# A change to a kernel

A Trainium2 kernel in raw Bass. Each change is traced through the code before it is run; then its result is given, and at the end why.

## The inputs

From the reference program:

~~~python
kernel_name = 'mk_flamingo_gated_d2_seqx_r4_995c9c'
~~~

The reference program's inputs, by name, type and shape:

~~~text
x: float32 [8, 256, 512]
ctx_2048: float32 [8, 256, 512]
g_xattn: float32 [2]
g_ffn: float32 [2]
L0_xattn_ssm_kernel: float32 [32, 512]
L0_xattn_D: float32 [32]
L0_ffn_w1: float32 [2048, 512]
L0_ffn_b1: float32 [2048]
L0_ffn_w2: float32 [512, 2048]
L0_ffn_b2: float32 [512]
L1_xattn_theta_w: float32 [128, 256]
L1_xattn_theta_b: float32 [128]
L1_xattn_phi_w: float32 [128, 256]
L1_xattn_phi_b: float32 [128]
L1_xattn_g_w: float32 [128, 256]
L1_xattn_g_b: float32 [128]
L1_xattn_ln_gamma: float32 [128, 512]
L1_xattn_ln_beta: float32 [128, 512]
L1_xattn_out_w: float32 [256, 128]
L1_xattn_out_b: float32 [256]
L1_ffn_w1: float32 [2048, 512]
L1_ffn_g1: float32 [512]
L1_ffn_w2: float32 [2048, 512]
L1_ffn_g2: float32 [512]
L1_ffn_w3: float32 [512, 2048]
L1_ffn_g3: float32 [2048]
~~~

## The kernel

This version passes the check below. Parts that the changes do not touch are left out, as marked.

~~~python
from contextlib import ExitStack, contextmanager
import concourse.bass as bass
from concourse import mybir
F32 = mybir.dt.float32
BF16 = mybir.dt.bfloat16
I16 = mybir.dt.int16
ALU = mybir.AluOpType
ACT = mybir.ActivationFunctionType
AX = mybir.AxisListType.X
RED = bass.bass_isa.ReduceOp
ds = bass.ds
P = 128
# ... lines 13 to 17 left out
class Steps:
    def __init__(self, eng, sem):
        self.eng, self.sem, self.base, self.k = eng, sem, 0, 0
    def done(self, ins):
        ins.then_inc(self.sem, 1)
        self.k += 1
    def wait(self):
        self.eng.wait_ge(self.sem, self.base + self.k)
    @contextmanager
    def loop(self, times, per):
        outer, before = self.base, self.k
        with self.eng.Fori(0, times) as i:
            self.base, self.k = outer + before + i * per, 0
            yield i
            assert self.k == per, (self.k, per)
        self.base, self.k = outer, before + times * per
def flamingo_gated_block(nc, x_d, ctx_d, g_xattn_d, g_ffn_d, ssm_d, D_d, fw1_d, fb1_d, fw2_d, fb2_d,
                         theta_w_d, theta_b_d, phi_w_d, phi_b_d, g_w_d, g_b_d, gamma_d, beta_d,
                         out_w_d, out_b_d, bw1_d, bg1_d, bw2_d, bg2_d, bw3_d, bg3_d, out_d):
    NB, DM, L = x_d.shape
    HEADS = ssm_d.shape[0]
    HD = DM // HEADS
    FF = fw1_d.shape[0]
    NT = NB * DM // P
    TB = DM // P
    LB = L // P
    FT = FF // P
    G = 4
    NG = NT // G
    HT = P // HD
    LAT = theta_w_d.shape[0]
    ROWS = LB * NB
    PAIRS = HD * 4 + HD // 2
    NPAD = P
    KLEN = NPAD + L
# ... lines 53 to 56 left out
    with ExitStack() as ctx:
        def sb(name, shape, dt=F32):
            return ctx.enter_context(nc.sbuf_tensor(name, shape, dt))
        def sem(name):
            return ctx.enter_context(nc.semaphore(name))
        KB = 256
        arena = sb("arena", [P, 176 * KB])
        def cut(kib, words, dt=F32):
            a = arena[:, int(kib * KB):int(kib * KB) + words]
            return a if dt == F32 else a.bitcast(dt)
        turn = sb("turn", [P, 16 * KB])
        x_res = cut(0, NT * L).rearrange("p (t l) -> p t l", t=NT)
        ctxT = cut(32, ROWS * DM).rearrange("p (r c) -> p r c", r=ROWS)
# ... lines 70 to 76 stand in the diff
        at += 2 * ROWS * 12 * 4 / 1024
        qdup = cut(at, 2 * ROWS * 16).rearrange("p (s r i) -> p s r i", s=2, r=ROWS)
        at += 2 * ROWS * 16 * 4 / 1024
        assert at <= 130
        hid = cut(0, NG * FT * L).rearrange("p (q f n) -> p q f n", q=NG, f=FT)
        order2 = [(q + 2) % NG for q in range(NG)]
        gated = cut(96, P)
# ... lines 84 to 86 left out
        fw1T = cut(144, 4096, BF16).rearrange("p (k f) -> p k f", k=LB)
# ... lines 88 to 109 left out
        hqi = cut(96, 1024, I16)
        hqb = cut(100, 1024, BF16)
        hqT = cut(104, 1024, BF16).rearrange("p (f n) -> p f n", f=FT)
        g12 = cut(164, 2 * L).rearrange("p (j n) -> p j n", j=2)
# ... lines 114 to 120 stand in the diff
        w2i = turn[:, 2048:3072].bitcast(I16)
        w2b = turn[:, 3072:4096].bitcast(BF16)
        hqi2 = turn[:, 0:2048].bitcast(I16).rearrange("p (s n) -> p s n", s=2)
        tmp2 = turn[:, 2048:2048 + 2 * L].rearrange("p (s n) -> p s n", s=2)
        tmp3 = tmp2
        identf = sb("identf", [P, P])
        identb = sb("identb", [P, P], BF16)
        mean_w = sb("mean_w", [P, P])
        mhalf = sb("mhalf", [P, G])
        eps_ln = sb("eps_ln", [P, G])
# ... lines 131 to 138 stand in the diff
        iw1 = sb("iw1", [P, FT])
        sw2 = sb("sw2", [P, LB])
        iw2 = sb("iw2", [P, LB])
# ... lines 142 to 145 left out
        mv2 = sb("mv2", [P, 2, G, 2])
        ve = sb("ve", [P, G])
        rstd2 = sb("rstd2", [P, 2, G])
# ... lines 149 to 164 left out
        gamma = late[:, 1024:1536]
        beta = late[:, 1536:2048]
# ... lines 167 to 173 stand in the diff
        asum = sb("asum", [P, 3, FT // 2])
        scol = sb("scol", [P, 3])
        smean = sb("smean", [P, 3])
        inv_s = sb("inv_s", [P, 3])
# ... lines 178 to 183 left out
        ps = ctx.enter_context(nc.psum_tensor("ps", [P, 8, 512], F32))
# ... lines 185 to 195 stand in the diff
        bsum_ready bsum_all binv_ready bw_in bw_ready btot_ready ath_ready
# ... lines 197 to 200 left out
        sil_done h_done sq_done r5_ready hg_done qs3_ready hqi3_ready hqb_ready hT_tr hT_out dn_done fin_done
# ... lines 202 to 208 stand in the diff
        toep_in = [sem(f"toep_in{s}") for s in range(2)]
        x_in = [sem(f"x_in{g}") for g in range(NG)]
        c_in = [sem(f"c_in{g}") for g in range(NG)]
        block = ctx.enter_context(nc.Block())
# ... lines 213 to 274 stand in the diff
                x1_made(sp, G * g + G - 2)
                x1_made(sp, G * g + G - 1)
                rows = slice(t, t + TB * (G - 1) + 1, TB)
                sp.dma_start(x1_d[:, rows, :], x_res[:, rows, :]).then_inc(S["x1_saved"], 16)
            sp.wait_ge(S["x1_saved"], 16 * NG)
            for c in range(1, LB):
                if c == 1:
                    sp.wait_ge(S["xqb_ready"], NG)
                else:
                    sp.wait_ge(S["w2_used"], c - 1)
                sp.dma_start(raw2[c % 2], w2c[c]).then_inc(w2_in[c % 2], 16)
            for g in range(NG):
# ... lines 287 to 289 left out
                sp.dma_start(x_res[:, G * g:G * g + G, :], x1_d[:, G * g:G * g + G, :]).then_inc(x1_back[g], 16)
# ... lines 291 to 304 left out
            def turned(dst, w, n):
                rows = tern_d[w].rearrange("(f k) -> f k", k=L if w < 2 else FF)
                src = rows[n * L:(n + 1) * L, :] if w < 2 else rows[:, n * L:(n + 1) * L]
                sp.dma_start_transpose(dst.bitcast(I16), src).then_inc(S["bw_in"], 16)
# ... lines 309 to 315 left out
            sp.dma_start(g3, bcast_rows(bg3_d, FF)).then_inc(S["gs_in"], 16)
            sp.dma_start(g12[:, 0, :], bcast_rows(bg1_d, L)).then_inc(S["gs_in"], 16)
            sp.dma_start(g12[:, 1, :], bcast_rows(bg2_d, L)).then_inc(S["gs_in"], 16)
            with sp.Fori(0, NT) as t:
                sp.wait_ge(S["fin_done"], t + 2)
                sp.dma_start(out_rows[:, ds(t, 1), :], x_res[:, ds(t, 1), :]).then_inc(S["stored"], 16)
            sp.wait_ge(S["stored"], 16 * NT)
        @block.gpsimd
# ... lines 324 to 330 stand in the diff
            pool.memset(mhalf[:, :], -0.5).then_inc(S["consts_set"], 1)
            pool.memset(eps_ln[:, :], LN_EPS).then_inc(S["consts_set"], 1)
            pool.memset(neg1[:, :], -1.0).then_inc(S["consts_set"], 1)
            for n, value in ((1, 1.0), (2, RMS_EPS)):
                pool.memset(rms_w[:, n:n + 1], value).then_inc(S["consts_set"], 1)
# ... lines 336 to 340 left out
            def rsqrt(dst, var, eps, tmp, ready):
                n = dst.shape[1]
                po.done(pool.tensor_tensor(tmp, var, eps[:, 0:n], ALU.add))
                po.wait()
                pool.tensor_tensor(dst, tmp, mhalf[:, 0:n], ALU.pow).then_inc(ready, 1)
            def norm_scales(g, ready, stats, used):
                u = g % 2
                pool.wait_ge(stats, G * g + G)
                po.done(pool.tensor_tensor(ve[:, :], mv2[:, u, :, 1], eps_ln[:, :], ALU.add))
                if g >= 1:
                    pool.wait_ge(ready, g)
                if g >= 2:
                    pool.wait_ge(used, G * (g - 1))
                po.done(pool.tensor_tensor(nmean[:, :], mv2[:, u, :, 0], neg1[:, :], ALU.mult))
                po.wait()
# ... lines 356 to 370 stand in the diff
                dst = kv[:, u].rearrange("p b (r n) -> p (b r) n", n=PAIRS)
                a = cdup[:, u, :, 0:8].unsqueeze(2).to_broadcast([P, ROWS, 4, 8])
                shifted = bass.AP(cdup.tensor, cdup[:, u].offset, [list(cdup.ap[0]), [12, ROWS], [1, 4], [1, 8]])
                pool.tensor_tensor(dst[:, :, 0:32].rearrange("p r (d i) -> p r d i", d=4), a, shifted, ALU.mult)
                pool.tensor_tensor(dst[:, :, 32:36], cdup[:, u, :, 0:4], cdup[:, u, :, 4:8],
                                   ALU.mult).then_inc(S["kv_ready"], 1)
            def add_halves(h, u):
                pool.wait_ge(S["prod_done"], h + 3)
                x = half[u]
                po.done(pool.tensor_tensor(x[:, :, 0:16], x[:, :, 0:16], x[:, :, 16:32], ALU.add))
# ... lines 381 to 389 stand in the diff
                for u in range(2):
                    add_halves(2 * i + u, u)
                    pairs(2 * i + u + 3, 1 - u)
            add_halves(HEADS - 4, 0)
            pairs(HEADS - 1, 1)
            for h in range(HEADS - 3, HEADS):
# ... lines 396 to 402 stand in the diff
                        pool.wait_ge(S["x1_out"], n + 1)
                        pool.tensor_tensor(x_res[:, order1[n], :], tmp1[:, pool_adds.index(n), :], x_res[:, order1[n], :],
                                           ALU.add).then_inc(S["x1_pool"], 1)
                norm_scales(g, S["rs1"], S["st1"], S["xn1_ready"])
            pool.wait_ge(S["amax_ready"], 1)
            pool.partition_all_reduce(amg[:, 0:1], am1[:, 0:1], P, RED.max).then_inc(S["amax_all"], 1)
            pool.wait_ge(S["xq_tr"], NG)
            for c in range(LB):
                pool.wait_ge(S["w2_used"], c + 1)
                if c >= 1:
                    pool.wait_ge(S["w2T_made"], c)
                pool.tensor_scalar(w2b, w2i, 1.0, 0.0, ALU.mult, ALU.add).then_inc(S["w2b_ready"], 1)
# ... lines 415 to 474 left out
        def _(act):
            ac = Steps(act, S["act_steps"])
            act.nop().then_inc(S["gelu_done"], 4)
            def normalise_tile(dst, t, n, ready):
# ... lines 479 to 570 stand in the diff
                dst = tmp1[:, pool_adds.index(n), :] if n in pool_adds else x_res[:, order1[n], :]
                act.activation(dst, ps[:, n % 8, :], ACT.Copy,
                               accum_out=row_sum[:, n:n + 1] if n < G else None).then_inc(S["x1_out"], 1)
            def first_stats():
# ... lines 575 to 577 left out
                for j in range(G):
                    ac.done(act.activation(junk1[:, j, :], x_res[:, order1[j], :], ACT.Square, bias=neg_mean[:, j:j + 1],
                                           accum_out=sq_sum[:, j:j + 1]))
                act.activation(mv2[:, 0, :, 0], neg_mean[:, :], ACT.Copy, scale=-1.0)
                ac.wait()
                act.activation(mv2[:, 0, :, 1], sq_sum[:, :], ACT.Copy, scale=1.0 / L).then_inc(S["st1"], G)
# ... lines 584 to 586 left out
                normalise_tile(xn1[:, order1[n], :], order1[n], n, S["xn1_ready"])
# ... lines 588 to 597 left out
            def quant_x(g):
# ... lines 599 to 601 left out
                act.activation(wqi[:, g % 2, 0:tiles * L], xn1[:, G * g:G * g + tiles, :].rearrange("p t l -> p (t l)"),
                               ACT.Copy, scale=isx[:, 0:1]).then_inc(S["xqi_ready"], 1)
            def gelu(r, q, tiles):
                for f in tiles:
                    act.wait_ge(S["mm1_done"], FT * r + f + 1)
# ... lines 607 to 613 stand in the diff
            first, second = range(FT // 2), range(FT // 2, FT)
# ... lines 615 to 618 left out
            def w2_quant(c):
                act.wait_ge(S["w2_scaled"], c + 1)
                if c >= 1:
                    act.wait_ge(S["w2b_ready"], c)
                act.activation(w2i, raw2[c % 2], ACT.Copy, scale=iw2[:, c:c + 1]).then_inc(S["w2_used"], 1)
            gelu(1, 3, range(12))
            act.wait_ge(S["xq_tr"], NG)
            w2_quant(0)
            gelu(1, 3, range(12, FT))
            act.wait_ge(S["x1_saved"], 16 * NG)
# ... lines 629 to 672 left out
            def exps(b, p):
                for k in range(4):
                    act.wait_ge(S["mx_ready"], 4 * b + k + 1)
                    act.activation(prob[:, p, k, :], ps[:, 3 + k, :], ACT.Exp, bias=nmx[:, k:k + 1],
                                   accum_out=rsum[:, k:k + 1]).then_inc(S["exp_done"], 1)
# ... lines 678 to 716 left out
            def silu(t, s, c):
                act.wait_ge(S["upa_done"], 4 * t + c + 1)
                act.activation(sil[:, c, :], ps[:, 3 + c % 2, :], ACT.Silu,
                               scale=q4[:, 11 + 2 * s:12 + 2 * s]).then_inc(S["sil_done"], 1)
            def h_quant(t, s):
                act.wait_ge(S["qs3_ready"], t + 1)
                for n in range(2):
                    act.activation(hqi[:, n * FF // 2:(n + 1) * FF // 2], hg[:, s, n * FF // 2:(n + 1) * FF // 2], ACT.Copy,
                                   scale=q4[:, 24:25]).then_inc(S["hqi3_ready"], 1)
# ... lines 726 to 730 left out
            def h_squares(t, s, n):
# ... lines 732 to 734 left out
                act.activation(junk[:, sl], hh[:, s, sl], ACT.Square, scale=FF ** -0.5,
                               accum_out=q4[:, 16 + n:17 + n]).then_inc(S["sq_done"], 1)
# ... lines 737 to 762 left out
        def _(pe):
            pe.nop().then_inc(S["y_ready"], 2)
            pe.wait_ge(S["consts_set"], 8)
            def weight_T(up, src, dst):
                for n in range(16):
                    kk, j = n // 4, n % 4
# ... lines 769 to 794 stand in the diff
                    if u % 2 == 0:
                        pe.wait_ge(toep_in[u // 2], 16 * i + 16)
                    pe.wait_ge(S["kv_ready"], h + 3)
                    pe.wait_ge(S["prod_done"], h + 1)
# ... lines 799 to 805 stand in the diff
                four_heads(i)
            pe.wait_ge(S["bsum_ready"], 1)
            pe.wait_ge(S["prod_done"], HEADS // 2 + 1)
            pe.matmul(ps[:, 0, NB * PAIRS:NB * PAIRS + 3], mean_w[:, :], scol[:, :], start=True, stop=True).then_inc(S["bsum_all"], 1)
# ... lines 810 to 821 stand in the diff
                    pe.wait_ge(S["o_done"], HEADS + 2)
# ... lines 823 to 827 left out
                for l in range(LB):
                    src = qT[:, l * NB + b, half * P:(half + 1) * P]
# ... lines 830 to 832 left out
            def rows_T(g):
# ... lines 834 to 836 left out
                dst = bank_bf(4 + 2 * (g % 2), 2)
# ... lines 838 to 840 left out
            def mm1(r, tiles):
                pe.wait_ge(S["xq_out"], r + 1)
                for f in tiles:
                    pe.wait_ge(S["gelu_done"], FT * r + f + 1)
                    for k in range(LB):
                        last = pe.matmul(ps[:, f % 4, :], fw1T[:, k, f * P:(f + 1) * P], xqT[:, k, ds(L * r, L)],
                                         start=(k == 0), stop=(k == LB - 1))
# ... lines 848 to 853 stand in the diff
            rows_T(3)
            mm1(1, range(FT // 2, FT))
            def w2_T(c, s):
                pe.wait_ge(S["w2b_ready"], c + 1)
                pe.wait_ge(S["w2T_out"], c + 1)
                weight_T(False, w2b, bank_bf(4 + 2 * s, 2)).then_inc(S["w2T_made"], 1)
            pe.wait_ge(S["xq_out"], NG)
# ... lines 861 to 866 left out
            pe.wait_ge(S["gelu_done"], NG * FT + 4)
# ... lines 868 to 1034 left out
        def _(v):
# ... lines 1036 to 1045 left out
            def stats(tiles, g, ready, used, made=None):
# ... lines 1047 to 1055 left out
                for j in range(len(tiles)):
                    v.bn_aggr(mv2[:, u, j, :], bn2[:, u, j, :]).then_inc(ready, 1)
            def q_copy(t):
# ... lines 1059 to 1102 stand in the diff
                pd, qd = prod[u], qdup[:, u]
                y = ps[:, 4 * u:4 * u + 4, 0:NB * PAIRS].rearrange("p l (b n) -> p l b n", n=PAIRS)
                v.wait_ge(S["y_ready"], h + 3)
                v.wait_ge(S["qd_ready"], h + 1)
                dv.done(v.tensor_tensor(spread(pd[:, :, 1:], [[32, ROWS], [9, 3], [1, 8]]), y[:, :, :, 8:32],
                                        spread(qd, [[16, ROWS], [0, 3], [1, 8]]), ALU.mult))
                v.tensor_tensor(spread(pd, [[32, ROWS], [9, 4]]), y[:, :, :, 32:36],
                                spread(qd[:, :, 4:], [[16, ROWS], [1, 4]]), ALU.mult)
                v.tensor_tensor(pd[:, :, 28:32], y[:, :, :, 32:36], spread(qd, [[16, ROWS], [1, 4]]), ALU.mult)
                dv.wait()
                dv.done(v.tensor_tensor(y[:, :, :, 0:32], y[:, :, :, 0:32],
                                        spread(qd, [[16, ROWS], [1, 4], [1, 8]]), ALU.mult))
# ... lines 1115 to 1127 stand in the diff
            dv.wait()
            dv.done(v.tensor_scalar(inv_s[:, :], smean[:, :], QUANT_EPS, None, ALU.add))
# ... lines 1130 to 1138 stand in the diff
                    dv.done(v.tensor_reduce(amax[:, n:n + 1], xn1[:, order1[n], :], AX, ALU.max, apply_absolute_value=True))
            for g in range(1, NG):
                stats([x_res[:, order1[G * g + j], :] for j in range(G)], g, S["st1"], S["rs1"],
# ... lines 1142 to 1193 left out
                v.tensor_copy(*w2T_place(c)).then_inc(S["w2T_out"], 1)
# ... lines 1195 to 1201 left out
            for n in range(7):
# ... lines 1203 to 1206 left out
                if n == 3:
                    dv.wait()
                    v.wait_ge(S["w2_scaled"], LB)
# ... lines 1210 to 1214 left out
            for f in range(G):
                v.wait_ge(S["gelu_done"], NG * FT - G + f + 1 + 4)
# ... lines 1217 to 1225 left out
            v.tensor_copy(hq[:, 0, 2:4, :].rearrange("p f n -> p (f n)"), hqi2[:, 0, 2 * L:4 * L])
# ... lines 1227 to 1233 stand in the diff
                for c in range(0 if q else 1, 4):
# ... lines 1235 to 1239 left out
            def to_residual(k):
                t = G * order2[k // G] + k % G
                v.wait_ge(S["xb_added"], k + 1)
                v.tensor_tensor(x_res[:, t, :], tmp2[:, k % 2, :], x_res[:, t, :], ALU.add).then_inc(S["x2_done"], 1)
# ... lines 1244 to 1318 left out
            def attn_end(b):
                for o in range(2):
                    row = ds(2 * b + o, 1)
# ... lines 1322 to 1489 left out
~~~

## The check

Each version is built for the chip and then run in the instruction-level simulator with its race detector on. The run must end, and the outputs must be finite and agree with the reference within bounds. A version can fail by a data race, a semaphore race, a deadlock, NaN or inf, wrong values, a read of memory that it has not written, or a refusal by the build. The simulator fills memory that was never written with NaN and refuses most reads of bytes that still belong to an earlier tile.

## Change 1, to the kernel above

~~~diff
--- before.py
+++ after.py
@@ -70,7 +70,6 @@
         xn1 = cut(32, NT * L).rearrange("p (t l) -> p t l", t=NT)
         qT = cut(64, ROWS * DM).rearrange("p (r c) -> p r c", r=ROWS)
         ctx_nat = cut(96, NT * L).rearrange("p (t l) -> p t l", t=NT)
-        raw = [cut(160, 2048), cut(168, 2048), cut(112, 2048), cut(120, 2048)]
         kv = cut(96, 2 * LB * NB * PAIRS).rearrange("p (s b n) -> p s b n", s=2, b=LB)
         at = 96 + 2 * LB * NB * PAIRS * 4 / 1024
         cdup = cut(at, 2 * ROWS * 12).rearrange("p (s r i) -> p s r i", s=2, r=ROWS)
@@ -114,7 +113,7 @@
         g3 = cut(168, 2048)
         wqi = turn[:, 0:2048].bitcast(I16).rearrange("p (s n) -> p s n", s=2)
         wqb = turn[:, 2048:4096].bitcast(BF16).rearrange("p (s n) -> p s n", s=2)
-        x0 = turn[:, 0:4 * L].rearrange("p (s l) -> p s l", s=4)
+        x0 = turn[:, 0:8 * L].rearrange("p (s l) -> p s l", s=8)
         toep = cut(130, 4 * L).rearrange("p (s l) -> p s l", s=4)
         prod, half = [[m.rearrange("p (r n) -> p r n", r=ROWS) for m in (turn[:, a:a + ROWS * 32], turn[:, a + 1024:a + 1024 + ROWS * 32])]
                       for a in (0, 2048)]
@@ -131,8 +130,9 @@
         rms_w = sb("rms_w", [P, 4])
         gates = sb("gates", [P, 4])
         tg = sb("tg", [P, 4])
-        crev = cut(138, 2 * L).rearrange("p (s l n) -> p s l n", s=2, l=LB)
+        b1n = cut(142, P)[0:FT, :]
         kpad = cut(132, KLEN)[0:HEADS, :]
+        kern = cut(138, L)[0:HEADS, :]
         dcol = sb("dcol", [HEADS, 1])
         b1 = sb("b1", [P, FT])
         sw1 = sb("sw1", [P, FT])
@@ -167,7 +167,7 @@
         raw2 = [late[:, :], turn[:, 0:2048]]
         tint = late[:, :].bitcast(I16).rearrange("p (s n) -> p s n", s=4)
         traw = [cut(160 + 4 * c, 2 * L) for c in range(4)]
-        TC = 3 * FF * L // (2 * P * L)
+        TC, WC = 3 * FF * L // (2 * P * L), FF * L // (2 * P * L)
         w3raw = cut(100, 8 * P).rearrange("p (n k) -> p n k", n=8)
         cols3 = sb("cols3", [P, 4])
         gbb = sb("gbb", [P, LAT])
@@ -185,11 +185,12 @@
         def bank_bf(b, n=1):
             return ps[:, b:b + n, :].rearrange("p b n -> p (b n)").bitcast(BF16)
         kpad_d = nc.dram_tensor("kpad_d", [HEADS, KLEN], F32, kind="Internal").ap()
+        w1_d = nc.dram_tensor("w1_d", [FF * L], I16, kind="Internal").ap()
         tern_d = nc.dram_tensor("tern_d", [3, FF * L], I16, kind="Internal").ap()
         x1_d = nc.dram_tensor("x1_d", [P, NT, L], F32, kind="Internal").ap()
         names = """consts_set ident_zeroed small_in gate_in k_in kz d_added k_stored
-        w2_scaled w2_used w2b_ready w2T_made w2T_out w_used sw_ready wqb_ready wT_made wT_out xn1_ready
-        c_rev c_tr c_out q_tr q_out st0 rs0 xn0_ready
+        w2_scaled w2_used w2b_ready w2T_made w2T_out sw_ready w1_in w1_ready b1_tr b1_out xn1_ready
+        c_tr c_out q_tr q_out_dve q_out_act st0 rs0 xn0_ready
         kv_ready y_ready cd_ready qd_ready prod_done o_done tern_used
         gated_made back_tr x1_out x1_pool b2_ready xb_added st1 rs1 x1_saved amax_ready amax_all sx_ready s1_ready xqi_ready xqb_ready xq_tr xq_out
         mm1_done gelu_done hmax_ready hmax_all sx2_ready hqi_ready hq_ready mm2_done a_out x2_done
@@ -202,7 +203,6 @@
         stored dve_steps pool_steps act_steps tanh_done swd_ready swb_made swb_out""".split()
         S = {n: sem(n) for n in names}
         x1_back = [sem(f"x1_back{g}") for g in range(NG)]
-        w_in = [sem(f"w_in{s}") for s in range(4)]
         w2_in = [sem(f"w2_in{s}") for s in range(2)]
         traw_in = [sem(f"traw_in{s}") for s in range(4)]
         tint_out = [sem(f"tint_out{s}") for s in range(4)]
@@ -213,62 +213,75 @@
         def bcast_rows(ap, n):
             return bass.AP(ap.tensor, ap.offset, [[0, P], [1, n]])
         order1 = [t for half in range(TB) for t in range(half, NT, TB)]
+        def sums_of(h):
+            return range(12 * h // 7, 12 * (h + 1) // 7) if h < 14 else ()
+        def w1_of(h):
+            return (h // 2,) if h % 2 and h < 2 * WC else ()
+        def values_of(h):
+            return range(12 * (h - 16) // 7, 12 * (h - 15) // 7) if 16 <= h < 30 else ()
+        stream = [item for h in range(HEADS) for item in
+                  [("sum", k) for k in sums_of(h)] + [("w1", n) for n in w1_of(h)] + [("value", k) for k in values_of(h)]]
+        place = {item: m for m, item in enumerate(stream)}
         pool_adds = [n for n in range(G, NT) if n % 2 == 1]
         def x1_made(eng, n):
             if n in pool_adds:
                 eng.wait_ge(S["x1_pool"], pool_adds.index(n) + 1)
             else:
                 eng.wait_ge(S["x1_out"], n + 1)
-        def w1T_place(c):
-            return fw1T[:, :, c * L:(c + 1) * L], bank_bf(2 * c, 2).rearrange("p (k n) -> p k n", k=LB)
         def w2T_place(c):
             return fw2T[:, :, c * P:(c + 1) * P], bank_bf(4 + 2 * (c % 2), 2).rearrange("p (f o) -> p f o", f=FT)
         @block.sync
         def _(sp):
+            sp.dma_start(kern, ssm_d).then_inc(S["k_in"], 16)
+            sp.dma_start(dcol[:, :], D_d.rearrange("(h o) -> h o", o=1)).then_inc(S["k_in"], 16)
             for g in range(NG):
                 sp.dma_start(x_res[:, G * g:G * g + G, :], x_rows[:, G * g:G * g + G, :]).then_inc(x_in[g], 16)
                 sp.dma_start(ctx_nat[:, G * g:G * g + G, :], ctx_rows[:, G * g:G * g + G, :]).then_inc(c_in[g], 16)
                 if g == 0:
-                    sp.dma_start(kpad[:, NPAD:KLEN], ssm_d).then_inc(S["k_in"], 16)
-                    sp.dma_start(dcol[:, :], D_d.rearrange("(h o) -> h o", o=1)).then_inc(S["k_in"], 16)
                     sp.dma_start(gates[:, 0:2], bcast_rows(g_xattn_d, 2)).then_inc(S["gate_in"], 16)
                     sp.dma_start(gates[:, 2:4], bcast_rows(g_ffn_d, 2)).then_inc(S["gate_in"], 16)
-            sp.wait_ge(S["d_added"], 1)
-            sp.dma_start(kpad_d, kpad[:, :]).then_inc(S["k_stored"], 16)
-            sp.dma_start(b1[:, :], fb1_d.rearrange("(f p) -> p f", p=P), allow_slow_non_contiguous=True).then_inc(S["small_in"], 16)
+            sp.dma_start(b1n, fb1_d.rearrange("(f p) -> f p", p=P)).then_inc(S["small_in"], 16)
             sp.dma_start(b2b[:, :], bcast_rows(fb2_d, L)).then_inc(S["small_in"], 16)
-            w1c = fw1_d.rearrange("(c j p) k -> c p j k", j=4, p=P)
             w2c = fw2_d.rearrange("(c p) f -> c p f", p=P)
-            for c in range(4):
-                if c >= 2:
-                    sp.wait_ge(S["c_rev"], G * (c + 1))
-                sp.dma_start(raw[c].rearrange("p (j k) -> p j k", j=4), w1c[c]).then_inc(w_in[c], 16)
+            def halves(m):
+                return m.rearrange("p (s k) -> p s k", s=2)
+            def w1_chunk(n):
+                return (fw1_d.rearrange("(n s p) k -> n p s k", s=2, p=P)[n],
+                        w1_d.rearrange("(n s p k) -> n p s k", s=2, p=P, k=L)[n], halves)
             def chunk(k):
                 w, n = k // 8, k % 8
                 if w < 2:
                     src = (bw1_d, bw2_d)[w].rearrange("(n s p) k -> n p s k", s=2, p=P)[n]
                     dst = tern_d[w].rearrange("(n s p k) -> n p s k", s=2, p=P, k=L)[n]
-                    return src, dst, lambda m: m.rearrange("p (s k) -> p s k", s=2)
+                    return src, dst, halves
                 src = bw3_d.rearrange("(r p) (c k) -> r c p k", p=P, c=2)[n // 2, n % 2]
                 dst = tern_d[2].rearrange("(r p c k) -> r c p k", p=P, c=2, k=2 * L)[n // 2, n % 2]
                 return src, dst, lambda m: m
-            def tern_load(m):
-                src, dst, split = chunk(m % TC)
+            def load(m):
+                kind, k = stream[m]
+                src, dst, split = (w1_chunk if kind == "w1" else chunk)(k)
                 sp.dma_start(split(traw[m % 4]), src).then_inc(traw_in[m % 4], 16)
-            def tern_store(k):
-                src, dst, split = chunk(k)
-                sp.dma_start(dst, split(tint[:, k % 4, :])).then_inc(tint_out[k % 4], 16)
+            def store(n):
+                src, dst, split = w1_chunk(n) if n < WC else chunk(n - WC)
+                sp.dma_start(dst, split(tint[:, n % 4, :])).then_inc(tint_out[n % 4], 16)
             for m in range(4):
-                sp.wait_ge(S["w_used"], m // 2 + 1)
-                tern_load(m)
-            for m in range(2 * TC):
+                load(m)
+            for m, (kind, k) in enumerate(stream):
+                if kind == "value" and k == 4:
+                    for c in range(4):
+                        sp.wait_ge(tint_out[c], 16 * WC // 4)
+                    for n in range(4):
+                        sp.dma_start_transpose(fw1T[:, :, n * L:(n + 1) * L].bitcast(I16),
+                                               w1_d.rearrange("(f k) -> f k", k=L)[n * L:(n + 1) * L, :]).then_inc(S["w1_in"], 16)
                 sp.wait_ge(S["tern_used"], m + 1)
-                if m >= TC:
-                    tern_store(m - TC)
-                if m + 4 < 2 * TC:
-                    tern_load(m + 4)
+                if kind == "w1":
+                    store(k)
+                if kind == "value":
+                    store(WC + k)
+                if m + 4 < len(stream):
+                    load(m + 4)
             for c in range(4):
-                sp.wait_ge(tint_out[c], 16 * TC // 4)
+                sp.wait_ge(tint_out[c], 16 * (WC + TC) // 4)
             sp.dma_start(raw2[0], w2c[0]).then_inc(w2_in[0], 16)
             for g in range(NG):
                 t = order1[G * g]
@@ -324,7 +337,7 @@
         def _(pool):
             po = Steps(pool, S["pool_steps"])
             pool.nop().then_inc(S["kv_ready"], 2)
-            pool.memset(kpad[:, 0:NPAD], 0.0).then_inc(S["kz"], 1)
+            pool.memset(kpad[:, L:KLEN], 0.0).then_inc(S["kz"], 1)
             pool.memset(identf[:, :], 0.0).then_inc(S["ident_zeroed"], 1)
             pool.memset(identb[:, :], 0.0).then_inc(S["ident_zeroed"], 1)
             pool.memset(mean_w[:, :], 1.0 / P).then_inc(S["consts_set"], 1)
@@ -356,15 +369,22 @@
                 po.done(pool.tensor_tensor(rstd2[:, u, :], ve[:, :], mhalf[:, :], ALU.pow))
                 po.wait()
                 pool.tensor_tensor(shift2[:, u, :], nmean[:, :], rstd2[:, u, :], ALU.mult).then_inc(ready, 1)
-            for t in range(NT):
-                if t % G == 0:
-                    norm_scales(t // G, S["rs0"], S["st0"], S["xn0_ready"])
-                    pool.wait_ge(c_in[t // G], 16)
-                if t >= 2:
-                    pool.wait_ge(S["c_tr"], t - 1)
-                row = ctx_nat[:, t, :]
-                backwards = bass.AP(row.tensor, row.offset + P - 1, [list(row.ap[0]), [P, LB], [-1, P]])
-                pool.tensor_scalar(crev[:, t % 2, :, :], backwards, 1.0, 0.0, ALU.mult, ALU.add).then_inc(S["c_rev"], 1)
+            for g in range(NG):
+                pool.wait_ge(S["st0"], G * g + G)
+                if g >= 1:
+                    pool.wait_ge(S["xn0_ready"], G * g)
+                po.done(pool.tensor_tensor(ve[:, :], mv2[:, g % 2, :, 1], eps_ln[:, :], ALU.add))
+                po.wait()
+                pool.tensor_tensor(rstd2[:, g % 2, :], ve[:, :], mhalf[:, :], ALU.pow).then_inc(S["rs0"], 1)
+                pool.wait_ge(S["rs0"], g + 1)
+                for j in range(G):
+                    t = G * g + j
+                    if t >= 8:
+                        pool.wait_ge(S["q_tr"], t - 7)
+                    row = x_res[:, t, :]
+                    backwards = bass.AP(row.tensor, row.offset + P - 1, [list(row.ap[0]), [P, LB], [-1, P]])
+                    pool.tensor_scalar(x0[:, t % 8, :].rearrange("p (l n) -> p l n", l=LB), backwards, mv2[:, g % 2, j, 0:1], rstd2[:, g % 2, j:j + 1],
+                                       ALU.subtract, ALU.mult).then_inc(S["xn0_ready"], 1)
             def pairs(h, u):
                 pool.wait_ge(S["cd_ready"], h + 1)
                 pool.wait_ge(S["y_ready"], h + 1)
@@ -381,9 +401,6 @@
                 po.wait()
                 pool.tensor_tensor(qT[:, :, ds(HD * h, HD)], x[:, :, 0:8], x[:, :, 8:16], ALU.add).then_inc(S["o_done"], 1)
             pairs(0, 0)
-            for c in range(2):
-                pool.wait_ge(S["w_used"], c + 1)
-                pool.tensor_scalar(wqb[:, c % 2, :], wqi[:, c % 2, :], 1.0, 0.0, ALU.mult, ALU.add).then_inc(S["wqb_ready"], 1)
             pairs(1, 1)
             pairs(2, 0)
             with po.loop(HEADS // 2 - 2, 2) as i:
@@ -396,7 +413,7 @@
                 add_halves(h, h % 2)
             pool.wait_ge(S["tanh_done"], 1)
             pool.wait_ge(S["y_ready"], HEADS + 1)
-            pool.tensor_tensor(gated, identf[:, :], tg[:, 0:1].to_broadcast([P, P]), ALU.mult).then_inc(S["gated_made"], 1)
+            pool.tensor_tensor(gated, bass.AP(identf[:, :].tensor, identf[:, :].offset + P - 1, [list(identf[:, :].ap[0]), [-1, P]]), tg[:, 0:1].to_broadcast([P, P]), ALU.mult).then_inc(S["gated_made"], 1)
             for g in range(NG):
                 for n in range(G * g, G * g + G):
                     if n in pool_adds:
@@ -479,92 +496,87 @@
                 g, j = n // G, n % G
                 act.activation(dst, x_res[:, t, :], ACT.Identity, scale=rstd2[:, g % 2, j:j + 1],
                                bias=shift2[:, g % 2, j:j + 1]).then_inc(ready, 1)
+            def channels(m, t):
+                b, half = t // 2, t % 2
+                return m[:, :, half * P:(half + 1) * P].rearrange("p (l b) c -> p l b c", b=NB)[:, :, b, :]
             def c_copy(t):
-                b, half = t // 2, t % 2
                 act.wait_ge(S["c_tr"], t + 1)
-                dst = ctxT[:, :, half * P:(half + 1) * P].rearrange("p (l b) c -> p l b c", b=NB)[:, :, b, :]
-                act.activation(dst, ps[:, 4 + t % 2, :].rearrange("p (l c) -> p l c", l=LB), ACT.Copy).then_inc(S["c_out"], 1)
-            for t in range(NT):
-                if t % G == 0:
-                    act.wait_ge(S["rs0"], t // G + 1)
-                if t >= 4:
-                    act.wait_ge(S["q_tr"], t - 3)
-                normalise_tile(x0[:, t % 4, :], t, t, S["xn0_ready"])
-                c_copy(t)
-            def quant(c):
-                act.wait_ge(S["sw_ready"], c + 1)
-                if c >= 2:
-                    act.wait_ge(S["wqb_ready"], c - 1)
-                for j in range(4):
-                    f = 4 * c + j
-                    last = act.activation(wqi[:, c % 2, j * L:(j + 1) * L], raw[c][:, j * L:(j + 1) * L],
-                                          ACT.Copy, scale=iw1[:, f:f + 1])
-                last.then_inc(S["w_used"], 1)
-            toeplitz = bass.AP(kpad_d.tensor, kpad_d.offset + NPAD - (P - 1), [[2 * KLEN, HEADS // 2], [1, P], [KLEN, 2], [1, L]])
+                act.activation(channels(ctxT, t), ps[:, t % 4, :].rearrange("p (l c) -> p l c", l=LB),
+                               ACT.Copy).then_inc(S["c_out"], 1)
+            def q_copy(t):
+                act.wait_ge(S["q_tr"], t + 1)
+                act.activation(channels(qT, t), ps[:, 4 + t % 4, :].rearrange("p (l c) -> p l c", l=LB),
+                               ACT.Copy).then_inc(S["q_out_act"], 1)
+            toeplitz = bass.AP(kpad_d.tensor, kpad_d.offset, [[2 * KLEN, HEADS // 2], [1, P], [KLEN, 2], [1, L]])
             def toep_load(r, s):
                 act.dma_start(toep[:, 2 * s:2 * s + 2, :],
-                              toeplitz[ds(r, 1)].rearrange("a p h l -> (a p) h l")).then_inc(toep_in[s], 16)
+                              toeplitz[r]).then_inc(toep_in[s], 16)
+            act.wait_ge(S["d_added"], 1)
+            act.dma_start(kpad_d, kpad[:, :]).then_inc(S["k_stored"], 16)
             act.wait_ge(S["gate_in"], 32)
             act.activation(tg[:, :], gates[:, :], ACT.Tanh).then_inc(S["tanh_done"], 1)
-            act.wait_ge(S["k_stored"], 16)
-            toep_load(0, 0)
-            toep_load(1, 1)
-            act.wait_ge(S["c_out"], NT)
+            for g in range(NG):
+                for t in range(G * g, G * g + G):
+                    c_copy(t)
+                if g == 0:
+                    act.wait_ge(S["k_stored"], 16)
+                    toep_load(0, 0)
+                    toep_load(1, 1)
+                for t in range(G * g + 1, G * g + G, 2):
+                    if g < NG - 1:
+                        q_copy(t)
             def repeat_c(h, u):
                 act.wait_ge(S["kv_ready"], h + 1)
                 csr = ctxT[:, :, ds(HD * h, HD)]
                 act.activation(cdup[:, u, :, 0:8], csr, ACT.Copy)
                 act.activation(cdup[:, u, :, 8:12], csr[:, :, 0:4], ACT.Copy).then_inc(S["cd_ready"], 1)
+            act.wait_ge(S["c_out"], NT)
             repeat_c(0, 0)
-            act.wait_ge(S["q_tr"], NT)
-            for c in range(4):
-                quant(c)
+            for t in range(NT - 3, NT, 2):
+                q_copy(t)
             repeat_c(1, 1)
-            act.wait_ge(S["q_out"], NT)
+            act.wait_ge(S["q_out_dve"], NT // 2)
+            act.wait_ge(S["q_out_act"], NT // 2)
             def repeat_q(h, u):
                 act.wait_ge(S["prod_done"], h + 1)
                 act.activation(qdup[:, u].rearrange("p r (d i) -> p r d i", d=2),
                                qT[:, :, ds(HD * h, HD)].unsqueeze(2).to_broadcast([P, ROWS, 2, 8]),
                                ACT.Copy).then_inc(S["qd_ready"], 1)
-            def magnitudes(k, n):
-                act.wait_ge(traw_in[n], 16 * (k + 1))
-                col = asum.rearrange("p w r -> p (w r)")[:, ds(4 * k + n, 1)]
-                act.activation(traw[n], traw[n], ACT.Abs, accum_out=col).then_inc(S["tern_used"], 1)
+            def arrived(item):
+                m = place[item]
+                act.wait_ge(traw_in[m % 4], 16 * (m // 4 + 1))
+                return traw[m % 4]
+            def magnitudes(k):
+                raw = arrived(("sum", k))
+                act.activation(raw, raw, ACT.Abs, accum_out=asum.rearrange("p w r -> p (w r)")[:, k:k + 1]).then_inc(S["tern_used"], 1)
+            def w1_quant(n):
+                raw = arrived(("w1", n))
+                act.wait_ge(S["sw_ready"], n + 1)
+                if n >= 4:
+                    act.wait_ge(tint_out[n % 4], 16 * (n // 4))
+                for j in range(2):
+                    last = act.activation(tint[:, n % 4, j * L:(j + 1) * L], raw[:, j * L:(j + 1) * L], ACT.Copy,
+                                          scale=iw1[:, 2 * n + j:2 * n + j + 1])
+                last.then_inc(S["tern_used"], 1)
             def ternary(k):
-                w, n = k // 8, k % 4
-                act.wait_ge(traw_in[n], 16 * (TC // 4 + k // 4 + 1))
-                if k >= 4:
-                    act.wait_ge(tint_out[n], 16 * (k // 4))
-                act.activation(tint[:, n, :], traw[n], ACT.Tanh, scale=inv_s[:, w:w + 1]).then_inc(S["tern_used"], 1)
-            def two_heads(i, steps, slot):
-                for u in range(2):
-                    repeat_q(2 * i + u + 1, 1 - u)
-                    repeat_c(2 * i + u + 2, u)
-                    if u and slot is not None:
-                        act.wait_ge(S["y_ready"], 2 * i + 4)
-                        toep_load(i + 2, slot)
-                    steps(u)
-            act.wait_ge(S["w_used"], 4)
+                raw, n = arrived(("value", k)), WC + k
+                act.wait_ge(tint_out[n % 4], 16 * (n // 4))
+                act.activation(tint[:, n % 4, :], raw, ACT.Tanh, scale=inv_s[:, k // 8:k // 8 + 1]).then_inc(S["tern_used"], 1)
             repeat_q(0, 0)
-            def sums(i):
-                def steps(u):
-                    for n in range(2 * u, 2 * u + 2):
-                        magnitudes(i, n)
-                return steps
-            def values(i):
-                def steps(u):
-                    for k in range(12 * (2 * i + u - 16) // 7, 12 * (2 * i + u - 15) // 7):
-                        if k == 0:
-                            act.wait_ge(S["binv_ready"], 1)
-                        ternary(k)
-                return steps
-            with act.Fori(0, 3) as i:
-                for v2 in range(2):
-                    two_heads(2 * i + v2, sums(2 * i + v2), v2)
-            for i in range(6, 8):
-                two_heads(i, lambda u: None, i % 2)
-            for i in range(8, 15):
-                two_heads(i, values(i), i % 2 if i < 14 else None)
+            for h in range(HEADS - 2):
+                repeat_q(h + 1, 1 - h % 2)
+                repeat_c(h + 2, h % 2)
+                if h % 2 and h < HEADS - 4:
+                    act.wait_ge(S["y_ready"], h + 3)
+                    toep_load(h // 2 + 2, h // 2 % 2)
+                for k in sums_of(h):
+                    magnitudes(k)
+                for n in w1_of(h):
+                    w1_quant(n)
+                if h == 16:
+                    act.wait_ge(S["binv_ready"], 1)
+                for k in values_of(h):
+                    ternary(k)
             repeat_q(HEADS - 1, 1)
             def x1_copy(n):
                 act.wait_ge(S["back_tr"], n + 1)
@@ -607,7 +619,7 @@
                     act.activation(hid[:, q, f, :], ps[:, f % 4, :],
                                    ACT.Gelu, bias=b1[:, f:f + 1], scale=s1[:, f:f + 1]).then_inc(S["gelu_done"], 1)
             act.wait_ge(S["sx_ready"], 1)
-            act.wait_ge(S["small_in"], 32)
+            act.wait_ge(S["b1_out"], 1)
             quant_x(0)
             quant_x(1)
             act.wait_ge(S["s1_ready"], 1)
@@ -769,26 +781,24 @@
                     at = j * L + kk * P if up else n * P
                     last = pe.transpose(dst[:, n * P:(n + 1) * P], src[:, at:at + P], identb[:, :])
                 return last
-            for t in range(NT):
-                pe.wait_ge(S["c_rev"], t + 1)
-                if t >= 2:
-                    pe.wait_ge(S["c_out"], t - 1)
-                for l in range(LB):
-                    last = pe.transpose(ps[:, 4 + t % 2, l * P:(l + 1) * P], crev[:, t % 2, l, :], identf[:, :])
-                last.then_inc(S["c_tr"], 1)
-                pe.wait_ge(S["xn0_ready"], t + 1)
-                if t >= 2:
-                    pe.wait_ge(S["q_out"], t - 1)
-                for l in range(LB):
-                    last = pe.transpose(ps[:, 6 + t % 2, l * P:(l + 1) * P], x0[:, t % 4, l * P:(l + 1) * P], identf[:, :])
-                last.then_inc(S["q_tr"], 1)
-            for c in range(4):
-                pe.wait_ge(S["wqb_ready"], c + 1)
-                if c == 2:
-                    pe.wait_ge(S["c_out"], NT)
-                    pe.wait_ge(S["q_out"], NT)
-                weight_T(True, wqb[:, c % 2, :], bank_bf(2 * c, 2)).then_inc(S["wT_made"], 1)
-            pe.wait_ge(S["wT_out"], 4)
+            for g in range(NG):
+                pe.wait_ge(c_in[g], 16)
+                for t in range(G * g, G * g + G):
+                    if t >= 4:
+                        pe.wait_ge(S["c_out"], t - 3)
+                    for l in range(LB):
+                        last = pe.transpose(ps[:, t % 4, l * P:(l + 1) * P], ctx_nat[:, t, l * P:(l + 1) * P], identf[:, :])
+                    last.then_inc(S["c_tr"], 1)
+                for t in range(G * g, G * g + G):
+                    pe.wait_ge(S["xn0_ready"], t + 1)
+                    if t >= 4:
+                        pe.wait_ge(S["q_out_act" if t % 2 else "q_out_dve"], t // 2 - 1)
+                    for l in range(LB):
+                        last = pe.transpose(ps[:, 4 + t % 4, l * P:(l + 1) * P], x0[:, t % 8, l * P:(l + 1) * P], identf[:, :])
+                    last.then_inc(S["q_tr"], 1)
+            pe.wait_ge(S["c_out"], NT)
+            pe.wait_ge(S["q_out_dve"], NT // 2)
+            pe.wait_ge(S["q_out_act"], NT // 2)
             def four_heads(i):
                 for u in range(4):
                     h, s = 4 * i + u, u % 2
@@ -799,7 +809,7 @@
                     for lo in range(LB):
                         for li in range(lo + 1):
                             last = pe.matmul(ps[:, 4 * s + lo, 0:NB * PAIRS],
-                                             toep[:, u, (lo - li) * P:(lo - li) * P + P],
+                                             toep[:, u, (LB - 1 - lo + li) * P:(LB - lo + li) * P],
                                              kv[:, s, li, :], start=(li == 0), stop=(li == lo))
                     last.then_inc(S["y_ready"], 1)
             with pe.Fori(0, HEADS // 8) as i:
@@ -810,12 +820,17 @@
             pe.wait_ge(S["binv_ready"], 1)
             with pe.Fori(0, HEADS // 8) as i:
                 four_heads(i + HEADS // 8)
+            pe.wait_ge(S["prod_done"], HEADS + 1)
+            pe.wait_ge(S["small_in"], 32)
+            pe.transpose(ps[:, 3, 0:FT], b1n, identf[0:FT, 0:FT]).then_inc(S["b1_tr"], 1)
             pe.wait_ge(S["gated_made"], 1)
             pe.wait_ge(S["o_done"], HEADS // 2 + 2)
             for n, t in enumerate(order1):
                 b, half = t // 2, t % 2
                 if n == 0:
                     pe.wait_ge(S["prod_done"], HEADS + 1)
+                if n == 3:
+                    pe.wait_ge(S["b1_out"], 1)
                 if n == 4:
                     pe.wait_ge(S["prod_done"], HEADS + 2)
                 if n == NT // 2:
@@ -848,6 +863,7 @@
                     last.then_inc(S["mm1_done"], 1)
             rows_T(0)
             rows_T(1)
+            pe.wait_ge(S["w1_ready"], 4)
             mm1(0, range(FT))
             mm1(1, range(FT // 2))
             rows_T(2)
@@ -1059,44 +1075,36 @@
                 b, half = t // 2, t % 2
                 v.wait_ge(S["q_tr"], t + 1)
                 dst = qT[:, :, half * P:(half + 1) * P].rearrange("p (l b) c -> p l b c", b=NB)[:, :, b, :]
-                v.tensor_copy(dst, ps[:, 6 + t % 2, :].rearrange("p (l c) -> p l c", l=LB)).then_inc(S["q_out"], 1)
+                v.tensor_copy(dst, ps[:, 4 + t % 4, :].rearrange("p (l c) -> p l c", l=LB)).then_inc(S["q_out_dve"], 1)
+            v.wait_ge(S["k_in"], 32)
+            v.wait_ge(S["kz"], 1)
+            dv.done(v.tensor_tensor(kern[:, 0:1], kern[:, 0:1], dcol[:, :], ALU.add))
+            dv.wait()
+            v.tensor_copy(kpad[:, 0:L], bass.AP(kern.tensor, kern.offset + L - 1, [list(kern.ap[0]), [-1, L]])).then_inc(S["d_added"], 1)
             for g in range(NG):
                 v.wait_ge(x_in[g], 16)
+                if g >= 2:
+                    v.wait_ge(S["xn0_ready"], G * (g - 1))
                 stats([x_res[:, G * g + j, :] for j in range(G)], g, S["st0"], S["rs0"])
-                if g == 0:
-                    v.wait_ge(S["k_in"], 32)
-                    v.wait_ge(S["kz"], 1)
-                    v.tensor_tensor(kpad[:, NPAD:NPAD + 1], kpad[:, NPAD:NPAD + 1], dcol[:, :], ALU.add).then_inc(S["d_added"], 1)
                 if g >= 1:
-                    for j in range(G):
-                        q_copy(G * (g - 1) + j)
-            for j in range(G):
-                q_copy(G * (NG - 1) + j)
+                    for t in range(G * (g - 1), G * g, 2):
+                        q_copy(t)
+            for t in range(NT - G, NT, 2):
+                q_copy(t)
             def scales(s, i, src, ready):
                 dv.done(v.tensor_reduce(s, src, AX, ALU.max, apply_absolute_value=True))
                 dv.wait()
                 dv.done(v.tensor_scalar(s, s, 1.0 / QMAX, QUANT_EPS, ALU.mult, ALU.max))
                 dv.wait()
                 v.reciprocal(i, s).then_inc(S[ready], 1)
-            def weights_out(c):
-                v.wait_ge(S["wT_made"], c + 1)
-                dst, src = w1T_place(c)
-                v.tensor_copy(dst, src).then_inc(S["wT_out"], 1)
-            for c in range(4):
-                v.wait_ge(w_in[c], 16)
-                scales(sw1[:, 4 * c:4 * c + 4], iw1[:, 4 * c:4 * c + 4], raw[c].rearrange("p (j k) -> p j k", j=4),
-                       "sw_ready")
-            def weights_widen(c):
-                v.wait_ge(S["w_used"], c + 1)
-                v.wait_ge(S["wqb_ready"], c)
-                v.wait_ge(S["wT_made"], c - 1)
-                v.tensor_copy(wqb[:, c % 2, :], wqi[:, c % 2, :]).then_inc(S["wqb_ready"], 1)
-            weights_widen(2)
-            weights_out(0)
-            weights_out(1)
-            weights_widen(3)
-            weights_out(2)
-            weights_out(3)
+            def w1_scales(n):
+                m = place["w1", n]
+                v.wait_ge(traw_in[m % 4], 16 * (m // 4 + 1))
+                scales(sw1[:, 2 * n:2 * n + 2], iw1[:, 2 * n:2 * n + 2], traw[m % 4].rearrange("p (j k) -> p j k", j=2), "sw_ready")
+            def w1_widen(c):
+                w = fw1T[:, :, c * L:(c + 1) * L]
+                v.wait_ge(S["w1_in"], 16 * 4)
+                v.tensor_copy(w, w.bitcast(I16)).then_inc(S["w1_ready"], 1)
             def spread(ap, dims):
                 return bass.AP(ap.tensor, ap.offset, [list(ap.ap[0])] + dims)
             def head(h, u):
@@ -1115,13 +1123,12 @@
                 dv.wait()
                 v.wait_ge(S["o_done"], h + 1)
                 v.tensor_tensor(half[u], y[:, :, :, 0:32], pd, ALU.add).then_inc(S["prod_done"], 1)
-            with dv.loop(6, 4) as i:
-                for u in range(2):
-                    head(2 * i + u, u)
-            for h in range(12, HEADS // 2 - 1):
+            for h in range(HEADS // 2 - 1):
                 head(h, h % 2)
+                if h % 2 == 0:
+                    w1_scales(h // 2)
                 if h == HEADS // 2 - 3:
-                    v.wait_ge(S["tern_used"], TC)
+                    v.wait_ge(S["tern_used"], place["sum", TC - 1] + 1)
                     v.tensor_reduce(scol[:, :], asum[:, :, :], AX, ALU.add).then_inc(S["bsum_ready"], 1)
             v.wait_ge(S["bsum_all"], 1)
             dv.done(v.tensor_scalar(smean[:, :], ps[:, 0, NB * PAIRS:NB * PAIRS + 3], P / (FF * L), None, ALU.mult))
@@ -1130,9 +1137,14 @@
             dv.wait()
             v.reciprocal(inv_s[:, :], inv_s[:, :]).then_inc(S["binv_ready"], 1)
             head(HEADS // 2 - 1, 1)
-            with dv.loop(HEADS // 4, 4) as i:
+            with dv.loop(HEADS // 4 - 2, 4) as i:
                 for u in range(2):
                     head(2 * i + HEADS // 2 + u, u)
+            for h in range(HEADS - 4, HEADS):
+                head(h, h % 2)
+                w1_widen(h - HEADS + 4)
+            v.wait_ge(S["b1_tr"], 1)
+            v.tensor_copy(b1[:, :], ps[:, 3, 0:FT]).then_inc(S["b1_out"], 1)
             def largest(g):
                 for n in range(G * g, G * g + G):
                     v.wait_ge(S["xn1_ready"], n + 1)
@@ -1227,7 +1239,6 @@
             v.wait_ge(S["hqi_ready"], 1)
             v.tensor_copy(hq[:, 0, 0:2, :].rearrange("p f n -> p (f n)"), hqi2[:, 0, 0:2 * L]).then_inc(S["hq_ready"], 1)
             v.wait_ge(S["swb_out"], 1)
-            v.wait_ge(S["small_in"], 32)
             v.tensor_scalar(sw2b[:, :], sw2b[:, :], sx[:, 1:2], tg[:, 2:3], ALU.mult, ALU.mult)
             v.tensor_scalar(b2b[:, :], b2b[:, :], tg[:, 2:3], None, ALU.mult).then_inc(S["b2_ready"], 1)
             def widen_h(q):
~~~

### Trace

1. Hunks in order.
- `raw` goes; `x0` grows from 4 to 8 slots of `turn`; `crev` goes; `b1n` (142 KiB) and `kern` (138 KiB) appear.
- `WC`, DRAM `w1_d`, new semaphores (`w1_in`, `w1_ready`, `b1_tr`, `b1_out`, `q_out_dve`, `q_out_act`) and `stream`/`place` appear.
- SP: one ring of sum, w1 and value items, plus DMA transposes into `fw1T`.
- Pool: normalises and reverses x into `x0`; `gated` becomes a reversed identity; the w1 widening goes.
- ACT: copies c and odd q tiles, stores `kpad_d`, and is unrolled over heads.
- PE: c in banks 0-3, q in 4-7, new `toep` columns, b1 transpose in bank 3.
- DVE: builds reversed `kpad`, copies even q tiles, runs `w1_scales`, `w1_widen` and the b1 copy; one `small_in` wait goes.

2. Sizes. The indexing gives L=512, LB=4, NT=16, TB=2, NB=8, HEADS=32, HD=8, FT=16, PAIRS=36, ROWS=32, KLEN=640. TC=24 and WC=8, so the stream has 56 items. In KiB: `kv` 96-105, `cdup` 105-108, `qdup` 108-112, `toep` 130-138, `kpad` 132-134.5, `kern` 138-140, `b1n` 142-142.5, `fw1T` 144-160, `traw` 160-176. `x0` takes 4096 words, exactly `turn`. Of these, only `kpad` meets `toep`, and the first `toep_load` stands behind `k_stored` 16.

3. Is the convolution still right? `kpad[m] = kern[511-m]`, zero from 512, so `toep[p,l] = kern[511-p-l]`. With columns `(LB - 1 - lo + li) * P + m'` the tap is `kern[(lo-li)*128 + 127 - m' - p]`. Here p is the natural input index, and the output index is 127-m', so the output comes out reversed inside each block. For lo=li with p+m'>127 the `kpad` index exceeds 511 and reads zero; the largest index is 127+511=638, under 640. D is added to `kern[:, 0:1]`, and `dv.wait()` separates it from the reversed copy. Taps are right.

4. Does everything else use the reversed order? `backwards` reverses each 128 block of x before the q transpose, so q meets y in one order. The product leaves through `gated[p,n] = identf[p,127-n]*tg`, and a product with it restores natural order. The matmul's own lines 830-832 are left out, but `gated` was already a scaled identity there. The reversals cancel. The pool op computes (x-mean)*rstd from `mv2[..., 0:1]` and `rstd2`, the same norm as scale plus shift.

5. Prologue slots. Pool t=8 waits `q_tr` 1, so tile 0 has left slot 0; t=15 waits 8, tile 7. `mv2`: DVE at g=2 waits `xn0_ready` 4, at g=3 8, so each old slot has been read. `ve` at g≥1 waits `xn0_ready` G*g.
PE c: t=4 waits `c_out` 1, t=15 waits 12, each freeing bank t%4. PE q: t=4 waits `q_out_dve` 1; t=5 waits `q_out_act` 1; t=13 waits 5, and odd tiles 1,3,5,7,9 make five. One engine feeds each counter, so no wait can be met by a mixture.

6. Could the prologue lock? ACT needs `k_stored`, which rests on `d_added`, `k_in` and `kz`, none of them downstream. ACT copies tiles 9 and 11 at g=2 before c 12. PE q 12 needs tile 8, which DVE copies after stats g=3, needing `xn0_ready` 8. `repeat_c(0,0)` before q 13 and 15 needs `kv_ready` 1, and a nop gives 2. No cycle. `cdup` and `kv` overwrite `ctx_nat` only after `c_out` 16, hence after the transposes that read it.

7. Head banks. PE waits `c_out` 16, `q_out_dve` 8 and `q_out_act` 8 before the first head matmul. ACT and DVE write different channel halves of `qT`, and `repeat_q` waits for both counters.

8. The stream. ACT order per h is sums, w1, values, the order of `stream`. Items 0-7 are s0,s1,s2,w0,s3,s4,s5,w1. Load m+4 follows `tern_used` m+1, so a slot is refilled after its reader; for w1 items ACT first waits `sw_ready` n+1, so DVE's read is over too.
Does DVE's `w1_scales(1)` after head 2 block ACT? It needs load 7, which follows item 3 (w0), done at h=1. In general item m-4 stands at h≤2n+1 on ACT; to get there ACT needs head 2n done (it is), pairs(2n+1) and, before the sums of h=2n+1, y of head 2n+1, which needs only head 2n-1 done. At h=13 DVE waits `place["sum",23]`+1=30, item 29, which ACT reaches with head 12 done and y of head 13. w1_7 is item 31; load 31 follows item 27 (w1_5). `binv_ready` at h=16 precedes head 15, which ACT's `repeat_q(17)` already needs. No cycle.

9. `tint` and `w1_d`. Slot n%4 with n=0..31; ACT waits `tint_out` 16*(n//4), the earlier stores of that slot. At value 4 SP waits 32 on each slot; ternary 0-3 had already waited 32, so the third store cannot stand in for a w1 store. The final wait is 128, eight stores per slot. Only then does `raw2[0]` reuse `late`.

10. `fw1T`. Four transposes from one queue fill [128,4,512] blocks from 512 rows each, in the form `turned` uses. Concurrency of transposes on two streams corrupts, by the Trainium skill's DMA page, but all of these are on SP. DVE waits the full 64, widens in place with equal addresses and widths, and PE waits `w1_ready` 4 before `mm1`. Scales `2n+j` match row f=(2n+j)*128+p.

11. Toeplitz loads: h=1 loads r=2 into slot 0 after `y_ready` 4, heads 0 and 1 done; h=27 loads r=15 into slot 1 after 30. Right.

12. b1. Bank 3: `prod_done` 33 means head 30, the last user of banks 0-3, is done; head 31 is in 4-7. `b1n` [16,128] times a 16x16 identity gives [128,16]. The Trainium skill's PSUM page makes two engines in one bank and quadrant an error; back transposes 0-2 use banks 0-2 and n=3 waits `b1_out`. The removed `small_in` wait before `b2b` is covered: PE waits 32 before `b1_tr`, which DVE has waited for. ACT's `b1_out` covers `b1` for GELU.

13. DVE heads: 0-14 unrolled, 15, then 6*2 from 16 to 27, then 28-31. The loop's four steps per trip match two `done` per head.

14. Unseen lines may place other buffers near 142 KiB or use `late` early; nothing printed does. The riskiest access is the in-place widening of `fw1T` after the DRAM round trip, closed by `v.wait_ge(S["w1_in"], 16 * 4)` and SP's four `tint_out` waits. No fault followed, so a pass is forecast.

Verdict before the run: it passes the check (chance of passing: 80 in 100).

### Result

The version passed the check. It also gave the right result on a Trainium2 chip.

## Why change 1 passed

A near version failed with a data race:

~~~text
RaceCondition: Single-core race (core 0)
READ(arena) without proper synchronization with prior op WRITE(arena) which is Activation instruction #23, but this READ is only synchronized with Activation instructions through #20.
Prior Instruction I-794 : ACT Activation wait:S[c_tr]>=13 out=[dt.float32@arena_set+9728:[[45056, 128], [2048, 4], [1, 128]]] in=[dt.float32@ps_set:[[4096, 128], [1, 512]], 0, 1, 0] func=ActivationFunctionType.Copy  update:S[c_out]++1
Current Instruction I-802 : ACT Activation wait:S[kv_ready]>=1 out=[dt.float32@arena_set+26880:[[45056, 128], [12, 32], [1, 8]]] in=[dt.float32@arena_set+8192:[[45056, 128], [256, 32], [1, 8]], 0, 1, 0] func=ActivationFunctionType.Copy 
~~~

From that version to this one:

~~~diff
--- before.py
+++ after.py
@@ -531,4 +531,5 @@
                 act.activation(cdup[:, u, :, 0:8], csr, ACT.Copy)
                 act.activation(cdup[:, u, :, 8:12], csr[:, :, 0:4], ACT.Copy).then_inc(S["cd_ready"], 1)
+            act.wait_ge(S["c_out"], NT)
             repeat_c(0, 0)
             for t in range(NT - 3, NT, 2):
~~~

The easiest place to break is ACT's own hand-over of `ctxT`. `c_copy` writes it sixteen times, and `repeat_c(0, 0)` then reads head 0's eight channels over all 32 rows, on the same engine. The `kv_ready` wait in `repeat_c` gives nothing here: `pool.nop().then_inc(S["kv_ready"], 2)` meets its value 1 in advance. The line that holds it is `act.wait_ge(S["c_out"], NT)`, placed just before `repeat_c(0, 0)`; each copy increments `c_out` once, so 16 means all copies have completed.

The near version lacks exactly this line. Its message pairs I-794, the copy that waits `c_tr` 13 (tile 12, written at word 9728, which is 8192 + 6*256), with I-802, the `repeat_c` read from word 8192, `[256, 32], [1, 8]`. The read takes in the row blocks that tile 12 writes. It was ordered only through Activation instruction #20, while the writer is #23.

The rule comes from the message: program order on ACT does not order a read after a write; a semaphore wait does. The Trainium skill's VectorE page supports it with a measured stale read of a ScalarE accumulator output used as the next op's scale. The kernel before the change had the same wait, after its prologue loop. This version also gave the right result on the chip.

The trace in hindsight. Step 6 came nearest: it orders `kv` and `cdup` after `c_out` 16, but only to protect `ctx_nat`. No step asks whether ACT's reads of `ctxT` follow its own copies, so the near version's hazard was not examined, and step 14 names `fw1T` as the riskiest access instead.

One false step. Step 8: "load 31 follows item 27 (w1_5)". Item 27 is ("sum", 21); w1_5 is item 25. Its conclusion of no cycle stands.

Step 4 rested on the left-out back transposes, and step 14 left unseen buffer placements open; the pass settles both for this check, the chip run for the result there.

To carry over. When a prologue is rewritten so that one engine both fills a buffer and then reads it, check for a wait on the fill's completion count before the first read; a wait already met by an initial nop increment does not serve.
